# A change to a kernel

A Trainium2 kernel in Tile for eight cores. Each change is traced through the code before it is run; then its result is given, and at the end why.

## The inputs

From the reference program:

~~~python
kernel_name = 'mk_conv_seq_d2_conv_nchw64_dc40f8'
~~~

The reference program's inputs, by name, type and shape, before any split over the cores:

~~~text
x: bfloat16 [4, 64, 80, 80]
L0_conv_mask: bfloat16 [1, 1, 80, 80]
L1_conv_mask: bfloat16 [1, 1, 80, 80]
~~~

## The kernel

This version passes the check below.

~~~python
import numpy as np
import ml_dtypes
import concourse.bass as bass
import concourse.tile as tile
from concourse import mybir
from concourse.libnrt import PhysicalAddress, get_dma_mask_from_physical, logical_to_physical_core_id
from concourse.kernels.custom_comms.operand import DstId, remote_transfer
BF = mybir.dt.bfloat16
F32 = mybir.dt.float32
ACTF = mybir.ActivationFunctionType
ALU = mybir.AluOpType
AX = mybir.AxisListType
ET = mybir.EngineType
PSUM = bass.MemoryType.PSUM
W = 41
M0 = 42
FL = 1888
NT = 13
SC = 10.0
ESC = 1e-4
GRP = [list(range(8))]
CH = [(0, 7), (7, 14)]
SEGS = [[(0, 6), (6, 11)], [(0, 7), (7, 11)]]
XO = M0 + 42
def input_shard_spec():
    return {"x": ("core_a", None, None, None)}
def _tables():
    offs = [dy * W + dx for dy in (-1, 0, 1) for dx in (-1, 0, 1)]
    band = np.zeros((3, 128, 128), np.float32)
    for k in (-1, 0, 1):
        for m in range(128):
            for d in offs:
                r = m + d - 128 * k
                if 0 <= r < 128:
                    band[k + 1, r, m] = 1.0
    valid = np.zeros((128, 14), np.float32)
    for t in range(14):
        for p in range(128):
            y, x = divmod(128 * t + p, W)
            valid[p, t] = 0.0 if (y < 40 and x < 40) else -30000.0
    tri = np.zeros((128, 40), np.float32)
    for k in (-1, 0, 1):
        for m in range(40):
            if 0 <= m + k < 40:
                tri[m + k, m] = 1.0
    flags = np.zeros((8, 128, 1), np.float32)
    flags[3::4] = -30000.0
    return band, valid, flags, tri
def _route(arm, peers, per):
    ps = arm.pa.phys
    base = arm.logical - arm.logical % 8
    taken, res = 0, []
    for r in peers:
        pd = logical_to_physical_core_id(base + r, arm.node_id_4, trn_type="TRN2")
        free = get_dma_mask_from_physical(ps, pd) & ~taken
        mine = [e for e in range(16) if free >> e & 1][:per]
        assert len(mine) == per, (ps, pd, per)
        m = sum(1 << e for e in mine)
        taken |= m
        res.append((PhysicalAddress.from_phys(pd), m))
    return res
def _engines(arm, src, dst):
    base = arm.logical - arm.logical % 8
    a = logical_to_physical_core_id(base + src, arm.node_id_4, trn_type="TRN2")
    b = logical_to_physical_core_id(base + dst, arm.node_id_4, trn_type="TRN2")
    return bin(get_dma_mask_from_physical(a, b)).count("1")
def kernel(tc, ins, outs):
    nc = tc.nc
    x = ins["x"]
    out = outs[0]
    band_np, valid_np, flags_np, tri_np = _tables()
    d_id = nc.inline_tensor(np.eye(128).astype(ml_dtypes.bfloat16))
    d_cst = nc.inline_tensor(np.concatenate([valid_np, band_np[0], band_np[1], band_np[2], tri_np], axis=1).astype(np.float32))
    d_flag = nc.inline_tensor(flags_np.reshape(8 * 128, 1))
    pid = nc.partition_id()
    q = pid % 4
    with tc.tile_pool(name="const", bufs=1) as cp, \
         tc.tile_pool(name="img", bufs=1) as ip, \
         tc.tile_pool(name="small", bufs=2) as sp, tc.tile_pool(name="slow", bufs=1) as slp, \
         tc.tile_pool(name="pg", bufs=3, space=PSUM) as pg, \
         tc.tile_pool(name="po", bufs=1, space=PSUM) as po, \
         tc.tile_pool(name="pm", bufs=2, space=PSUM) as pm, \
         tc.manual_schedule():
        def rows41(ap, r0, n):
            return ap[:, M0 + W * r0: M0 + W * (r0 + n)].rearrange("p (a b) -> p a b", b=W)
        XX = ip.tile([128, 80, 80], BF, name="XX")
        YO = [XX, ip.tile([128, 80, 80], BF, name="XX2")]
        nc.sync.dma_start(XX[0:64, 0:40], x[0, :, 0:40, :])
        nc.scalar.dma_start(XX[0:64, 40:80], x[0, :, 40:80, :])
        nc.scalar.preload_act_table_set("natural_log_exp_and_others")
        identB = cp.tile([128, 128], BF, name="identB")
        nc.gpsimd.dma_start(identB[:], d_id[:, :])
        C = cp.tile([128, 438], F32, name="C")
        nc.gpsimd.dma_start(C[:], d_cst[:, :])
        mk = cp.tile([40, 2, 80], BF, name="mk")
        nc.sync.dma_start(mk[:, 0], ins["L0_conv_mask"][0, 0, 0:80:2, :])
        nc.sync.dma_start(mk[:, 1], ins["L1_conv_mask"][0, 0, 0:80:2, :])
        flag = cp.tile([128, 1], F32, name="flag")
        nc.gpsimd.dma_start(flag[:], d_flag[bass.ds(pid * 128, 128), :])
        VB = [C[:, 0:14]]
        tag = [0]
        bandF = [C[:, 14 + 128 * k:142 + 128 * k] for k in range(3)]
        PBs = [[ip.tile([128, FL], BF, name=f"PB{b}{v}") for v in range(2)] for b in range(2)]
        FFs = [ip.tile([128, 2, FL], BF, name=f"FF{b}") for b in range(2)]
        FRs = [ip.tile([128, 2, 1792], BF, name=f"FR{b}") for b in range(2)]
        bTs = [ip.tile([128, 14, 2, 128], BF, name=f"bT{b}") for b in range(2)]
        def segs(nm):
            return [[ip.tile([128, 14, r1 - r0, 42], BF, name=f"{nm}{b}{k}") for k, (r0, r1) in enumerate(SEGS[b])] for b in range(2)]
        As, Bs, Ds = segs("A"), segs("B"), segs("D")
        E_ = ip.tile([128, 14, SEGS[1][1][1] - SEGS[1][1][0], 42], BF, name="E")
        U_ = ip.tile([128, 14, SEGS[1][1][1] - SEGS[1][1][0], 42], BF, name="U")
        EX_ = ip.tile([128, 14, 42], BF, name="EX")
        Rs = [ip.tile([128, 11, 42], BF, name=f"R{b}") for b in range(2)]
        PLs = [ip.tile([128, 2, 451], BF, name=f"PL{b}") for b in range(2)]
        def zero_pb(e, b, v):
            P_ = PBs[b][v]
            e.memset(P_[:, 0:M0 + W], 0.0)
            e.memset(P_[:, M0 + 40 * W:FL], 0.0)
            c = 40 if v == 1 else 0
            e.memset(rows41(P_[:], 1, 39)[:, :, c:c + 1], 0.0)
        def zero_ff(e, b):
            e.memset(FFs[b][64:128, 0, FL - 1:FL], 0.0)
            e.memset(FFs[b][64:128, 1, FL - 41:FL], 0.0)
        zero_pb(nc.vector, 0, 1)
        zero_ff(nc.vector, 0)
        ones32 = cp.tile([128, 32], BF, name="ones32")
        nc.vector.memset(ones32[:], 1.0)
        o32 = cp.tile([128, 128], BF, name="o32")
        nc.vector.memset(o32[:], 0.125)
        zz = cp.tile([128, 480], BF, name="zz")
        nc.vector.memset(zz[:], 0.0)
        tiny = cp.tile([128, 1], F32, name="tiny")
        nc.vector.memset(tiny[:], 1e-20)
        zero_pb(nc.vector, 1, 1)
        zero_ff(nc.vector, 1)
        zero_pb(nc.gpsimd, 0, 0)
        zero_pb(nc.gpsimd, 1, 0)
        def zero_a(b):
            for k in range(2):
                nc.gpsimd.memset(As[b][k][:, :, :, 0:1], 0.0)
                nc.gpsimd.memset(As[b][k][:, :, :, 41:42], 0.0)
        def zero_n(b):
            nc.gpsimd.memset(Rs[b][:], 0.0)
            for k in range(2):
                nc.gpsimd.memset(Bs[b][k][0:41, 0], 0.0)
                nc.gpsimd.memset(Bs[b][k][:, 13], 0.0)
                nc.gpsimd.memset(Ds[b][k][0:1, 0], 0.0)
                for t0, _ in CH:
                    nc.gpsimd.memset(Ds[b][k][:, t0, 0, 0:1], 0.0)
            nc.gpsimd.memset(PLs[b][:], 0.0)
            if b:
                nc.gpsimd.memset(E_[:], 0.0)
                nc.gpsimd.memset(EX_[:], 0.0)
        def dei(eng, b, v, h, r0, n):
            P_ = PBs[b][v]
            eng(rows41(P_[64 * h:64 * h + 64], r0 + h, n)[:, :, (1 - v):(1 - v) + 40], XX[64 * b:64 * b + 64, 2 * r0 + h:2 * (r0 + n):2, (1 - v):80:2])
        xs = [None, None]
        nsl = [0]
        Zps = [None, None]
        def PF(b, dqs, early, ff0=nc.vector.tensor_copy):
            FF, FR, PB, bT = FFs[b], FRs[b], PBs[b], bTs[b]
            f = PB[1][0:64]
            dqs[0].dma_start(FF[64:128, 0, 0:FL - 1], PB[1][0:64, 1:FL])
            dqs[1].dma_start(FF[64:128, 1, 0:FL - W], PB[1][0:64, W:FL])
            dqs[2].dma_start(FR[0:64, 0, bass.ds(q * 410, 451)], PB[1][0:64, bass.ds(q * 410 + XO, 451)])
            if early:
                nc.gpsimd.tensor_copy(FF[0:64, 1], f)
            else:
                dqs[2].dma_start(FF[0:64, 1], f)
                dqs[2].dma_start(FR[0:64, 1], f[:, XO:XO + 1792])
            C2 = sp.tile([128, 16], F32, name="C2")
            nc.vector.memset(C2[:], 0.0)
            sq = sp.tile([128, 14, 64], F32, name="sq", bufs=1)
            pts = []
            for h in range(2):
                pt = pm.tile([128, 8, 128], BF, name="pt", tag="pm")
                pts.append(pt)
                lo, hi = 7 * h, 7 * h + 7
                for t in range(lo, hi):
                    nc.tensor.transpose(pt[:, t - lo, 0:64], PB[1][0:64, M0 + 128 * t:M0 + 128 * t + 128], identB[0:64, 0:64])
                nc.scalar.activation(sq[:, lo:hi], pt[:, 0:7, 0:64], ACTF.Square)
                if h == 1 and early:
                    nc.vector.tensor_copy(FF[0:64, 0], f)
                yield
            for h in range(2):
                lo, hi = 7 * h, 7 * h + 7
                nc.vector.reduce_sum(C2[:, 1 + lo:1 + hi], sq[:, lo:hi], axis=AX.X)
                nc.scalar.copy(bT[:, lo:hi, 1, 0:64], pts[h][:, 0:7, 0:64])
                yield
            pn = pm.tile([128, 512], F32, name="pn", tag="pm")
            for k in range(3):
                nc.tensor.matmul(pn[:, 0:14], bandF[k], C2[:, k:k + 14], start=(k == 0), stop=(k == 2))
            yield
            n2 = sp.tile([128, 14], F32, name="n2")
            nc.vector.tensor_scalar(n2[:], pn[:, 0:14], ESC * ESC, None, op0=ALU.max)
            y0 = sp.tile([128, 14], F32, name="y0")
            nc.scalar.activation(y0[:], n2[:], ACTF.Ln)
            nc.scalar.activation(y0[:], y0[:], ACTF.Exp, scale=-0.5)
            if early:
                nc.scalar.copy(FR[0:64, 1], f[:, XO:XO + 1792])
            else:
                ff0(FF[0:64, 0], f)
            yield
            ta = sp.tile([128, 14], F32, name="ta")
            nc.vector.scalar_tensor_tensor(ta[:], n2[:], -0.5, y0[:], op0=ALU.mult, op1=ALU.mult)
            nc.vector.tensor_tensor(ta[:], ta[:], y0[:], op=ALU.mult)
            nc.vector.scalar_tensor_tensor(y0[:], ta[:], 1.5, y0[:], op0=ALU.add, op1=ALU.mult)
            yield
            xn = sp.tile([128, 14], F32, name="xn")
            nc.vector.tensor_tensor(xn[:], n2[:], y0[:], op=ALU.mult)
            nsl[0] += 1
            sl = cp.tile([128, 14], F32, name=f"sl{nsl[0]}")
            xhl = sp.tile([128, 3, 2, 14], BF, name="xhl")
            nc.vector.tensor_copy(xhl[:, 1:3, 0], xn[:].unsqueeze(1).broadcast_to([128, 2, 14]))
            nc.vector.tensor_scalar(xhl[:, 0:3:2, 1], xn[:].unsqueeze(1).broadcast_to([128, 2, 14]), -1.0, None, op0=ALU.mult)
            nc.vector.tensor_tensor(xhl[:, 0, 0], xn[:], xhl[:, 1, 0], op=ALU.subtract)
            nc.vector.tensor_tensor(xhl[:, 1, 1], xhl[:, 1, 0], xn[:], op=ALU.subtract)
            nc.vector.tensor_scalar(sl[:], y0[:], SC, None, op0=ALU.mult)
            xs[b] = sl
            yield
            xp = pm.tile([84, 1024], BF, name="xp", tag="pm")
            nc.tensor.transpose(xp[:, 0:128], xhl[:].rearrange("p a b c -> p (a b c)"), identB[:])
            xr = sp.tile([84, 128], BF, name="xr")
            nc.vector.tensor_copy(xr[:], xp[:, 0:128])
            dqs[3].dma_start(FR[64:67].rearrange("r i (t f) -> r (i t) f", f=128), xr[:])
        def PR(b):
            PB, bT = PBs[b], bTs[b]
            for v in (1, 0):
                p0 = 64 if v else 0
                for h in range(2):
                    pt = pm.tile([128, 8, 128], BF, name="pt", tag="pm")
                    lo, hi = 7 * h, 7 * h + 7
                    for t in range(lo, hi):
                        nc.tensor.transpose(pt[:, t - lo, p0:128], PB[v][p0:128, M0 + 128 * t:M0 + 128 * t + 128], identB[p0:128, p0:128])
                    nc.scalar.copy(bT[:, lo:hi, v, p0:128], pt[:, 0:7, p0:128])
                    yield
        def zsum(b, s_, t0, t1):
            r0, r1 = SEGS[b][s_]
            n = 40 * (r1 - r0)
            for t in range(t0, t1):
                gq = t % 4
                nc.tensor.matmul(Zps[b][32 * gq:32 * gq + 32, 0:n].rearrange("p (a b) -> p a b", b=40), ones32[:], As[b][s_][:, t, :, 1:41], start=(t < 4), stop=(t >= 9), skip_group_check=True)
        def G(b, s_, pre=0):
            FF, FR, A = FFs[b], FRs[b], As[b][s_]
            r0, r1 = SEGS[b][s_]
            nr = r1 - r0
            def mv(i, off):
                a = FF[:, i, bass.ds(q * 410 + (M0 + off + W * r0), W * nr)]
                return a.rearrange("p (a b) -> p a b", b=W)[:, :, 0:40]
            Ps = {}
            def head(t):
                P = pg.tile([128, 512], F32, name="P")
                Pv = P[:, 0:40 * nr].rearrange("p (a b) -> p a b", b=40)
                for i, dy in enumerate((-1, 0, 1)):
                    off = dy * W - 1
                    nc.tensor.matmul(Pv, FF[:, 0, M0 + 128 * t + off:M0 + 128 * t + off + 128], mv(0, off), start=(i == 0), stop=False)
                off = -W + 1
                nc.tensor.matmul(Pv, FF[:, 1, M0 + 128 * t + off:M0 + 128 * t + off + 128], mv(1, off), start=False, stop=False)
                Ps[t] = Pv
            for t in range(pre):
                head(t)
                yield
            for t in range(NT):
                if t >= pre:
                    head(t)
                yield
                Pv = Ps.pop(t)
                nc.tensor.matmul(Pv, FR[0:67, 1, 128 * t:128 * t + 128], FR[0:67, 0, bass.ds(q * 410 + W * r0, W * nr)].rearrange("p (a b) -> p a b", b=W)[:, :, 0:40], start=False, stop=True)
                nc.scalar.activation(A[:, t, :, 1:41], Pv, ACTF.Exp, bias=VB[0][:, t:t + 1], scale=xs[b][:, t:t + 1])
                if t == 6:
                    Zps[b] = pg.tile([128, 512], F32, name="Zp", tag="z", bufs=1)
                if t in (6, 10):
                    zsum(b, s_, t - 6, t - 2)
                yield
        def N(b, s_, yq, wq, mq=None, ez=None):
            A, B, D, R = As[b][s_], Bs[b][s_], Ds[b][s_], Rs[b]
            mq = mq or nc.sync
            r0, r1 = SEGS[b][s_]
            nr = r1 - r0
            w = 20 * nr
            zsum(b, s_, 8, 13)
            nc.gpsimd.memset(A[:, 13], 0.0)
            yield
            Zh = sp.tile([128, 2 * w], BF, name=f"Zh{s_}")
            if ez is None:
                nc.scalar.copy(Zh[:], Zps[b][:, 0:2 * w])
            else:
                nc.vector.tensor_tensor(Zh[:], Zps[b][:, 0:2 * w], ez[:, 40 * r0:40 * r1], op=ALU.add)
            yield
            ZR = pm.tile([128, 512], F32, name="ZR", tag="pm")
            nc.tensor.matmul(ZR[:, 0:2 * w], o32[:], Zh[:], start=True, stop=True)
            yield
            Lz = sp.tile([128, 2 * w], F32, name=f"Lz{s_}")
            nc.scalar.activation(Lz[:], ZR[:, 0:2 * w], ACTF.Ln, bias=tiny[:])
            m = 2 * w - (40 if r1 == 11 else 0)
            nc.scalar.activation(R[:, r0:r0 + m // 40, 1:41], Lz[:, 0:m].rearrange("p (a b) -> p a b", b=40), ACTF.Exp, scale=-1.0)
            if r1 == 11:
                nc.scalar.activation(R[:, 10, 1:41], Lz[:, m:], ACTF.Exp, scale=-1.0, bias=flag[:])
            yield
            F = 42 * nr
            Af = A[:].rearrange("p t a b -> p (t a b)")
            Bf = B[:].rearrange("p t a b -> p (t a b)")
            Df = D[:].rearrange("p t a b -> p (t a b)")
            A3, B3, D3 = (z[:].rearrange("p t a b -> p t (a b)") for z in (A, B, D))
            Rf = R[:, r0:r1].rearrange("p a b -> p (a b)")
            for (t0, t1) in CH:
                t1 = min(t1, 13)
                nc.vector.tensor_tensor(A3[:, t0:t1], A3[:, t0:t1], Rf.unsqueeze(1).broadcast_to([128, t1 - t0, F]), op=ALU.mult)
                mq.dma_start(Bf[41:128, t0 * F:t1 * F], Af[0:87, t0 * F:t1 * F])
                yq.dma_start(Bf[0:41, (t0 + 1) * F:(t1 + 1) * F], Af[87:128, t0 * F:t1 * F])
                yield
            for (t0, t1) in CH:
                nc.vector.tensor_tensor(A3[:, t0:t1, 42:F], A3[:, t0:t1, 42:F], B3[:, t0:t1, 0:F - 42], op=ALU.add)
                if s_:
                    nc.vector.tensor_tensor(A[:, t0:t1, 0], A[:, t0:t1, 0], Bs[b][s_ - 1][:, t0:t1, SEGS[b][s_ - 1][1] - SEGS[b][s_ - 1][0] - 1], op=ALU.add)
                mq.dma_start(Df[1:128, t0 * F + 1:t1 * F], Af[0:127, t0 * F:t1 * F - 1])
                u1 = min(t1, 13)
                wq.dma_start(Df[0:1, (t0 + 1) * F + 1:(u1 + 1) * F], Af[127:128, t0 * F:u1 * F - 1])
                yield
            for (t0, t1) in CH:
                nc.vector.tensor_tensor(A[:, t0:t1, :, 1:42], A[:, t0:t1, :, 1:42], D[:, t0:t1, :, 1:42], op=ALU.add)
                yield
        def N1(b, s_, yq, wq):
            A, B, D = As[b][s_], Bs[b][s_], Ds[b][s_]
            r0, r1 = SEGS[b][s_]
            F = 42 * (r1 - r0)
            g = N(b, s_, None, None)
            for _ in range(3):
                next(g)
                yield
            Bl = Bs[b][s_ - 1]
            nl = Bl.shape[2] - 1
            nc.gpsimd.memset(D[:, 13], 0.0)
            next(g)
            nc.scalar.dma_start(EX_[1:128, :, 1:42], Bl[0:127, :, nl, 0:41])
            nc.gpsimd.dma_start(EX_[0:1, 1:14, 1:42], Bl[127:128, 0:13, nl, 0:41])
            yield
            Af, Bf, Df, Ef = (z[:].rearrange("p t a b -> p (t a b)") for z in (A, B, D, E_))
            A3 = A[:].rearrange("p t a b -> p t (a b)")
            Rf = Rs[b][:, r0:r1].rearrange("p a b -> p (a b)")
            for (t0, t1) in CH:
                t1 = min(t1, 13)
                nc.vector.tensor_tensor(A3[:, t0:t1], A3[:, t0:t1], Rf.unsqueeze(1).broadcast_to([128, t1 - t0, F]), op=ALU.mult)
                nc.sync.dma_start(Bf[41:128, t0 * F:t1 * F], Af[0:87, t0 * F:t1 * F])
                nc.gpsimd.dma_start(Bf[0:41, (t0 + 1) * F:(t1 + 1) * F], Af[87:128, t0 * F:t1 * F])
                nc.scalar.dma_start(Ef[42:128, t0 * F + 1:t1 * F], Af[0:86, t0 * F:t1 * F - 1])
                nc.gpsimd.dma_start(Ef[0:42, (t0 + 1) * F + 1:(t1 + 1) * F], Af[86:128, t0 * F:t1 * F - 1])
                nc.sync.dma_start(Df[1:128, t0 * F + 1:t1 * F], Af[0:127, t0 * F:t1 * F - 1])
                nc.scalar.dma_start(Df[0:1, (t0 + 1) * F + 1:(t1 + 1) * F], Af[127:128, t0 * F:t1 * F - 1])
                yield
            for (t0, t1) in CH:
                nc.vector.tensor_tensor(U_[:, t0:t1, 0], A[:, t0:t1, 0], Bl[:, t0:t1, nl], op=ALU.add)
                nc.vector.tensor_tensor(U_[:, t0:t1, 1:], A[:, t0:t1, 1:], B[:, t0:t1, 0:r1 - r0 - 1], op=ALU.add)
                yield
                nc.vector.tensor_tensor(D[:, t0:t1, 0, 1:42], D[:, t0:t1, 0, 1:42], EX_[:, t0:t1, 1:42], op=ALU.add)
                nc.vector.tensor_tensor(D[:, t0:t1, 1:, 1:42], D[:, t0:t1, 1:, 1:42], E_[:, t0:t1, 0:r1 - r0 - 1, 1:42], op=ALU.add)
                if t0 == 0:
                    nc.vector.tensor_tensor(U_[:, t0:t1, :, 1:42], U_[:, t0:t1, :, 1:42], D[:, t0:t1, :, 1:42], op=ALU.add)
                yield
        def GM1(b, s_, O):
            bT = bTs[b]
            r0, r1 = SEGS[b][s_]
            for i, (t0, t1) in enumerate(CH):
                for k, T in enumerate((U_, Ds[b][s_]) if i else (U_,)):
                    for t in range(t0, t1):
                        K = 128 if t < 13 else 17
                        for v in (0, 1):
                            nc.tensor.matmul(O[v][:, W * r0:W * r1].rearrange("p (a b) -> p a b", b=W), bT[0:K, t, v, :], T[0:K, t, :, 1:42], start=(t == 0 and k == 0), stop=(t == 13 and k == 1))
                    yield
        def GM(b, s_, O, vs):
            bT, A = bTs[b], As[b][s_]
            r0, r1 = SEGS[b][s_]
            for t in range(14):
                K = 128 if t < 13 else 17
                for v in vs:
                    nc.tensor.matmul(O[v][:, W * r0:W * r1].rearrange("p (a b) -> p a b", b=W), bT[0:K, t, v, :], A[0:K, t, :, 1:42], start=(t == 0), stop=(t == 13))
                yield
        def newO():
            return [po.tile([128, 512], F32, name=f"O{v}") for v in range(2)]
        def pl_copy(b, O, PL, v, s_, p0, p1, eng):
            c = 1 - v
            r0, r1 = SEGS[b][s_]
            src = O[v][p0:p1, W * r0:W * r1].rearrange("p (a b) -> p a b", b=W)[:, :, c:c + 40]
            dst = PL[p0:p1, v, W * r0:W * r1].rearrange("p (a b) -> p a b", b=W)[:, :, c:c + 40]
            if eng is nc.vector:
                eng.tensor_copy(dst, src)
            else:
                eng.copy(dst, src)
        def EX(b):
            PL, PB = PLs[b], PBs[b]
            O = newO()
            with tc.collective(replica_groups=GRP, shared_outs=[PB[0][:], PB[1][:]], sems=3, stream=("x", b, tag[0])) as cc:
                def send(k, s_, parts):
                    r0, r1 = SEGS[b][s_]
                    per = 4 // len(parts)
                    for arm in tc.SwitchCoreId([ET.Pool], n=512):
                        rank = arm.logical % 8
                        g, qq = rank // 4, rank % 4
                        rt = _route(arm, [4 * g + i for i in range(4)] * len(parts), per)
                        tr = []
                        for i, (v, h) in enumerate(parts):
                            j0 = max(r0, 1 if (h or qq) else 0)
                            j1 = min(r1, 10 if (qq == 3 and not h) else 11)
                            n = W * (j1 - j0)
                            o = M0 + W * (10 * qq + j0)
                            for pa, m in rt[4 * i:4 * i + 4]:
                                tr.append(remote_transfer(dst_ids=[DstId(rid=pa.rid, pnc=pa.pnc)], dma_engine_mask=m, remote_sem=cc.sems[k].sem, src=PL[64 * h:64 * h + 64, v, W * j0:W * j1], dst=PB[v][64 * h:64 * h + 64, o:o + n]))
                        cc.remote_dma_fused(tr)
                    return 4 * len(parts) * per
                yield
                yield from GM(b, 0, O, (1, 0))
                pl_copy(b, O, PL, 1, 0, 0, 128, nc.scalar)
                pl_copy(b, O, PL, 0, 0, 0, 128, nc.vector)
                n0 = send(0, 0, [(1, 0), (1, 1), (0, 0), (0, 1)])
                yield
                yield from GM(b, 1, O, (1,))
                pl_copy(b, O, PL, 1, 1, 0, 64, nc.scalar)
                n1 = send(1, 1, [(1, 0)])
                yield
                yield from GM(b, 1, O, (0,))
                pl_copy(b, O, PL, 1, 1, 64, 128, nc.vector)
                pl_copy(b, O, PL, 0, 1, 0, 128, nc.scalar)
                cc.wait_inc(cc.sems[0], n0, acquire=[PB[v][64 * h:64 * h + 64] for v, h in [(1, 0), (1, 1), (0, 0), (0, 1)]])
                cc.wait_inc(cc.sems[1], n1, acquire=[PB[1][0:64]])
                n2 = send(2, 1, [(1, 1), (0, 0), (0, 1)])
                yield
                cc.wait_inc(cc.sems[2], n2, acquire=[PB[v][64 * h:64 * h + 64] for v, h in [(1, 1), (0, 0), (0, 1)]])
                yield
        fcs = []
        def FC():
            with tc.collective(replica_groups=GRP, shared_outs=[YO[0][:], YO[1][:]], sems=4, stream=("f", tag[0])) as cc:
                fcs.append(cc)
                yield
            yield
        def FIN(b, gm1):
            O = newO()
            Y = sp.tile([64, 22, 80], BF, name="Y")
            OUT = YO[b][:].rearrange("p a c -> p (a c)")
            def ycopy(s_, O, es):
                r0, r1 = SEGS[b][s_]
                for v in range(2):
                    for h in range(2):
                        src = O[v][64 * h:64 * h + 64, W * r0:W * r1].rearrange("p (a b) -> p a b", b=W)[:, :, (1 - v):(1 - v) + 40]
                        es[v](Y[:, 2 * r0 + (1 - h):2 * r1:2, (1 - v):80:2], src)
            vc, ac = nc.vector.tensor_copy, nc.scalar.copy
            cc = fcs[-1]
            def send(s_):
                r0, r1 = SEGS[b][s_]
                for arm in tc.SwitchCoreId([ET.Pool], n=512):
                    rank = arm.logical % 8
                    g, qq = rank // 4, rank % 4
                    ((pa, m),) = _route(arm, [0], _engines(arm, rank, 0))
                    lo = max(2 * r0, 1 if qq == 0 else 2)
                    hi = min(2 * r1, 21 if qq == 3 else 22)
                    y0 = 20 * qq - 1 + lo
                    cc.remote_dma_fused([remote_transfer(dst_ids=[DstId(rid=pa.rid, pnc=pa.pnc)], dma_engine_mask=m, remote_sem=cc.sems[2 * b + s_].sem, src=Y[:].rearrange("p a b -> p (a b)")[:, lo * 80:hi * 80], dst=OUT[64 * g:64 * g + 64, y0 * 80:(y0 + hi - lo) * 80])])
            def cuts(z, s_):
                e = 2 * SEGS[b][0][1]
                if s_ == 0:
                    return [z.rearrange("p (q r) -> p q r", q=4)[:, :, 80:(e - 1) * 80], z[:, 0:80]]
                o = (e - 1) * 80
                return [z[:, o:o + 4800].rearrange("p (q r) -> p q r", q=3)[:, :, 0:(22 - e) * 80], z[:, o + 4800:]]
            def wait(s_):
                for arm in tc.SwitchCoreId([ET.Pool], n=512):
                    if arm.logical % 8 == 0:
                        cc.wait_inc(cc.sems[2 * b + s_], sum(_engines(arm, r, 0) for r in range(8)), acquire=cuts(OUT, s_))
            yield
            yield from GM(b, 0, O, (0, 1))
            ycopy(0, O, (ac, ac) if b else (vc, ac))
            send(0)
            yield
            O2 = [pg.tile([128, 512], F32, name="P") for _ in range(2)] if b else O
            yield from gm1(b, O2)
            ycopy(1, O2, (vc, ac) if b else (vc, vc))
            send(1)
            yield
            wait(0)
            store(b, 0, [nc.sync, nc.sync])
            wait(1)
            store(b, 1, [nc.sync, nc.sync])
            yield
        stored = {}
        def put_out(b, s_, g, eng, dst, src):
            ins_ = eng.dma_start(dst, src).ins
            if s_ == 0:
                stored.setdefault((b, g), []).append(ins_)
            else:
                for o_ in stored[b, g]:
                    tc.declare_no_dep(ins_, o_, reason="the two stores write different rows")
        def store(b, s_, engs):
            if s_ == 0:
                for g in range(2):
                    stored[b, g] = []
            e = 2 * SEGS[b][0][1]
            for g in range(2):
                src = YO[b][64 * g:64 * g + 64].rearrange("p a c -> p (a c)")
                dst = out[2 * g + b].rearrange("c a e -> c (a e)")
                if s_ == 0:
                    def cut(z):
                        return z.rearrange("p (q r) -> p q r", q=4)[:, :, 80:(e - 1) * 80]
                    put_out(b, s_, g, engs[g], cut(dst), cut(src))
                    put_out(b, s_, g, engs[g], dst[:, 0:80], src[:, 0:80])
                else:
                    o = (e - 1) * 80
                    def cut(z):
                        return z[:, o:o + 4800].rearrange("p (q r) -> p q r", q=3)[:, :, 0:(22 - e) * 80]
                    put_out(b, s_, g, engs[g], cut(dst), cut(src))
                    put_out(b, s_, g, engs[g], dst[:, o + 4800:], src[:, o + 4800:])
        def drain(g):
            for _ in g:
                pass
        def step(g, n=1):
            for _ in range(n):
                if next(g, 0) == 0:
                    return
        def weave(main, plan):
            i = 0
            for _ in main:
                for fn in plan.get(i, ()):
                    fn()
                i += 1
            for k in sorted(plan):
                if k >= i:
                    for fn in plan[k]:
                        fn()
        def adv(g, n=1):
            return lambda: step(g, n)
        nc.sync.dma_start(XX[64:128], x[1])
        dei(nc.vector.tensor_copy, 0, 1, 0, 0, 20)
        dei(nc.vector.tensor_copy, 0, 1, 0, 20, 20)
        mf = cp.tile([40, 2, 42], F32, name="mf")
        nc.gpsimd.memset(mf[:], 0.0)
        mb = cp.tile([40, 2, 40], F32, name="mb")
        ne = cp.tile([40, 2, 40], F32, name="ne")
        cnt = cp.tile([40, 2], F32, name="cnt")
        nm = cp.tile([128, 2], F32, name="nm")
        any_ = cp.tile([1, 1], F32, name="any")
        fl = cp.tile([1, 1], mybir.dt.int32, name="fl")
        ones_f = cp.tile([40, 128], F32, name="ones_f")
        nc.gpsimd.memset(ones_f[:], 1.0)
        def mask_a():
            nc.vector.tensor_copy(mf[:, :, 1:41], mk[:, :, 0:80:2])
            nc.vector.tensor_tensor(mb[:], mf[:, :, 0:40], mf[:, :, 1:41], op=ALU.add)
            nc.vector.tensor_tensor(mb[:], mb[:], mf[:, :, 2:42], op=ALU.add)
        def mask_s():
            ms = pg.tile([128, 512], F32, name="P")
            nc.tensor.matmul(ms[0:40, 0:80], C[0:40, 398:438], mb[:].rearrange("p a b -> p (a b)"), start=True, stop=True)
            return ms
        def mask_b(ms):
            nc.vector.tensor_scalar(ne[:].rearrange("p a b -> p (a b)"), ms[0:40, 0:80], 0.0, None, op0=ALU.not_equal)
            nc.vector.reduce_sum(cnt[:], ne[:], axis=AX.X)
        def mask_c():
            mn = pg.tile([128, 512], F32, name="P")
            nc.tensor.matmul(mn[:, 0:2], ones_f[:], cnt[:], start=True, stop=True)
            return mn
        def mask_d(mn):
            nc.vector.tensor_copy(nm[:], mn[:, 0:2])
            nc.vector.tensor_tensor(any_[:], nm[0:1, 0:1], nm[0:1, 1:2], op=ALU.add)
            nc.vector.tensor_scalar(fl[:], any_[:], 1.0, None, op0=ALU.min)
        pf0 = PF(0, [nc.sync, nc.sync, nc.sync, nc.sync], True)
        pf1 = PF(1, [nc.sync, nc.sync, nc.gpsimd, nc.sync], False)
        pr0 = PR(0)
        pr1 = PR(1)
        g00 = G(0, 0, 3)
        def warm(n):
            Q = pg.tile([128, 512], F32, name="P")
            for _ in range(n):
                nc.tensor.matmul(Q[:, 0:480], o32[:], zz[:], start=True, stop=True)
        mask_a()
        step(pf0, 2)
        ms = mask_s()
        step(pf0, 2)
        mask_b(ms)
        step(pf0)
        mn = mask_c()
        dei(nc.vector.tensor_copy, 1, 1, 0, 0, 40)
        step(pf0, 1)
        mask_d(mn)
        step(pf0, 1)
        drain(pf0)
        zero_a(0)
        zero_n(0)
        zero_a(1)
        zero_n(1)
        xs0 = xs[0]
        rv = nc.values_load(fl[0:1, 0:1], min_val=0, max_val=1)
        with tc.If(rv == 0) as cmp:
            NSTEP = [3, 4, 6, 7, 9, 12, 25, 28, 42, 45]
            def put(p, base, steps, fn):
                for o in steps:
                    p.setdefault(base + o, []).append(fn)
            def stream(segs, p):
                i = 0
                for gen in segs:
                    for _ in gen:
                        for fn in p.pop(i, ()):
                            fn()
                        i += 1
                for k in sorted(p):
                    for fn in p.pop(k):
                        fn()
            def chain(*gs):
                for g in gs:
                    yield from g
            def layer(b0_extra, b1_extra, nxt):
                pass
            S = nc.sync
            P_ = nc.gpsimd
            n00, n01 = N(0, 0, S, P_), N(0, 1, S, P_)
            n10, n11 = N(1, 0, S, S), N(1, 1, P_, S)
            ex0 = EX(0)
            step(g00, 3)
            p = {}
            put(p, 1, [0], lambda: dei(nc.vector.tensor_copy, 0, 1, 1, 0, 40))
            put(p, 4, [0], lambda: dei(nc.vector.tensor_copy, 0, 0, 0, 0, 40))
            put(p, 7, [0], lambda: dei(nc.vector.tensor_copy, 0, 0, 1, 0, 40))
            for k, (v, h) in enumerate([(1, 1), (0, 0), (0, 1)]):
                put(p, 12 + k, [0], lambda v=v, h=h: dei(nc.gpsimd.tensor_copy, 1, v, h, 0, 40))
            put(p, 10, [0, 2, 5, 7, 10, 13, 16, 18, 22], adv(pf1))
            put(p, 34, [0, 3, 6, 9], adv(pr0))
            put(p, 56, [0, 4, 8, 12], adv(pr1))
            put(p, 26, NSTEP, adv(n00))
            put(p, 52, NSTEP, adv(n01))
            put(p, 78, NSTEP, adv(n10))
            put(p, 74, range(16), adv(ex0))
            put(p, 40, [0], lambda: nc.gpsimd.memset(YO[1][:], 0.0))
            stream([g00, G(0, 1), G(1, 0), G(1, 1)], {k: v for k, v in p.items() if k < 104})
            drain(n01)
            pf0 = PF(0, [nc.sync, nc.sync, nc.gpsimd, nc.sync], False, nc.scalar.copy)
            ex1 = EX(1)
            step(n11, 2)
            step(ex0, 2)
            step(n11)
            step(ex0, 3)
            step(n10)
            step(ex0, 4)
            step(n11)
            step(ex0, 6)
            step(n11, 2)
            step(ex0, 15)
            step(pf0, 2)
            drain(ex0)
            step(pf0, 2)
            step(n10)
            step(pf0)
            step(ex1, 5)
            step(pf0)
            drain(n10)
            step(pf0)
            step(ex1, 4)
            step(pf0)
            step(n11)
            g00 = G(0, 0, 3)
            step(g00)
            drain(pf0)
            step(n11)
            step(g00, 2)
            step(ex1, 7)
            pf1 = PF(1, [nc.sync, nc.sync, nc.gpsimd, nc.sync], False)
            pr0 = PR(0)
            pr1 = PR(1)
            p = {}
            put(p, 0, [1, 2], adv(n11))
            put(p, 5, [0], adv(ex1, 15))
            put(p, 7, [0], adv(ex1, 17))
            put(p, 12, [0, 1, 2, 3, 5, 8, 10, 12, 14], adv(pf1))
            put(p, 28, [0, 2, 4, 6], adv(pr0))
            n00, n01 = N(0, 0, S, P_), N(0, 1, S, P_)
            n10, n11 = N(1, 0, S, P_), N1(1, 1, None, None)
            put(p, 26, NSTEP, adv(n00))
            put(p, 52, NSTEP, adv(n01))
            put(p, 78, NSTEP, adv(n10))
            put(p, 59, [0, 4, 8, 12], adv(pr1))
            f0 = FIN(0, lambda b, O: GM(b, 1, O, (0, 1)))
            fc = FC()
            put(p, 74, [0], adv(fc))
            put(p, 74, range(16), adv(f0))
            stream([g00, G(0, 1), G(1, 0), G(1, 1)], {k: v for k, v in p.items() if k < 104})
            drain(n01)
            drain(pr1)
            step(n11, 2)
            step(f0, 2)
            step(n11)
            step(f0, 3)
            step(n10)
            step(n11)
            step(f0, 9)
            step(n11, 2)
            step(f0)
            warm(9)
            drain(f0)
            drain(n10)
            f1 = FIN(1, lambda b, O: GM1(b, 1, O))
            step(n11, 4)
            step(f1, 16)
            drain(n11)
            drain(f1)
            drain(fc)
        with cmp.Else():
            tag[0] = 1
            xs[0] = xs0
            dmm = nc.dram_tensor("mm_rows", [2 * 1792], F32)
            padrow = slp.tile([1, 152], F32, name="padrow")
            nc.vector.memset(padrow[:], 0.0)
            mm = slp.tile([40, 2, 41], F32, name="mm")
            nc.vector.memset(mm[:], 0.0)
            nc.vector.tensor_scalar(mm[:, :, 0:40], ne[:], -1.0, 1.0, op0=ALU.mult, op1=ALU.add)
            identF = slp.tile([128, 128], F32, name="identF")
            nc.vector.tensor_copy(identF[:], identB[:])
            wm = slp.tile([128, 128], BF, name="wm")
            nc.vector.memset(wm[0:64], 0.0)
            nc.vector.memset(wm[64:128], -10.0)
            mms, vbs, pbs = [], [], []
            for k in range(2):
                row = dmm[1792 * k:1792 * k + 1792]
                nc.sync.dma_start(row[1640:1792].rearrange("(o f) -> o f", o=1), padrow[:])
                nc.sync.dma_start(row[0:1640].rearrange("(y x) -> y x", x=41), mm[:, k])
                mrow = slp.tile([14, 128], F32, name="mrow")
                nc.sync.dma_start(mrow[:], row.rearrange("(t f) -> t f", f=128))
                mp = pm.tile([128, 512], F32, name="mp", tag="pm")
                nc.tensor.matmul(mp[:, 0:14], mrow[:], identF[0:14, 0:14], start=True, stop=True)
                mcol = cp.tile([128, 14], F32, name=f"mcol{k}")
                nc.vector.tensor_copy(mcol[:], mp[:, 0:14])
                vb = cp.tile([128, 14], F32, name=f"vb{k}")
                nc.vector.tensor_scalar(vb[:], mcol[:], 30000.0, -30000.0, op0=ALU.mult, op1=ALU.add)
                mms.append(mcol)
                vbs.append(vb)
            def SM(b, k):
                FF, FR = FFs[b], FRs[b]
                slm = slp.tile([128, 14], F32, name="slm")
                nc.vector.tensor_tensor(slm[:], xs[b][:], mms[k][:], op=ALU.mult)
                run = slp.tile([128, 440], F32, name="run")
                nc.vector.memset(run[:], -30000.0)
                def mv(i, off):
                    a = FF[:, i, bass.ds(q * 410 + (M0 + off), W * 11)]
                    return a.rearrange("p (a b) -> p a b", b=W)[:, :, 0:40]
                for t in range(NT):
                    P = pg.tile([128, 512], F32, name="P")
                    Pv = P[:, 0:440].rearrange("p (a b) -> p a b", b=40)
                    for i, dy in enumerate((-1, 0, 1)):
                        off = dy * W - 1
                        nc.tensor.matmul(Pv, FF[:, 0, M0 + 128 * t + off:M0 + 128 * t + off + 128], mv(0, off), start=(i == 0), stop=False)
                    off = -W + 1
                    nc.tensor.matmul(Pv, FF[:, 1, M0 + 128 * t + off:M0 + 128 * t + off + 128], mv(1, off), start=False, stop=True)
                    ts = slp.tile([128, 440], F32, name="ts")
                    nc.vector.tensor_scalar(ts[:], P[:, 0:440], slm[:, t:t + 1], C[:, t:t + 1], op0=ALU.mult, op1=ALU.add)
                    nc.vector.tensor_tensor(run[:], run[:], ts[:], op=ALU.max)
                mx = slp.tile([40, 11], F32, name="mx")
                for j in range(11):
                    tp = pm.tile([128, 512], F32, name="tp", tag="pm")
                    nc.tensor.matmul(tp[0:40, 0:128], run[:, 40 * j:40 * j + 40], identF[:], start=True, stop=True)
                    nc.vector.reduce_max(mx[:, j:j + 1], tp[0:40, 0:128], axis=AX.X)
                nc.vector.tensor_scalar(mx[:], mx[:], 0.1, None, op0=ALU.mult)
                hl = slp.tile([40, 3, 11], BF, name="hl")
                nc.vector.tensor_copy(hl[:, 1:3], mx[:].unsqueeze(1).broadcast_to([40, 2, 11]))
                nc.vector.tensor_tensor(hl[:, 0], mx[:], hl[:, 1], op=ALU.subtract)
                hp = pm.tile([33, 1024], BF, name="hp", tag="pm")
                nc.tensor.transpose(hp[:, 0:40], hl[:].rearrange("p a b -> p (a b)"), identB[0:40, 0:40])
                hr = slp.tile([33, 41], BF, name="hr")
                nc.vector.memset(hr[:], 0.0)
                nc.vector.tensor_copy(hr[:, 0:40], hp[:, 0:40])
                nc.sync.dma_start(FR[64:67, 0, bass.ds(q * 410, 451)].rearrange("r (j c) -> r j c", c=41), hr[:])
                ep = pm.tile([128, 512], F32, name="ep", tag="pm")
                nc.tensor.matmul(ep[:, 0:440].rearrange("p (a b) -> p a b", b=40), wm[0:66, :], FR[0:66, 0, bass.ds(q * 410, 451)].rearrange("p (a b) -> p a b", b=W)[:, :, 0:40], start=True, stop=True)
                ez = slp.tile([128, 440], F32, name="ez")
                nc.scalar.activation(ez[:], ep[:, 0:440], ACTF.Exp)
                nc.vector.tensor_scalar(ez[:], ez[:], nm[:, k:k + 1], 0.25, op0=ALU.mult, op1=ALU.mult)
                return ez
            for v, h in ((1, 1), (0, 0), (0, 1)):
                for b in range(2):
                    dei(nc.vector.tensor_copy, b, v, h, 0, 40)
            nc.gpsimd.memset(YO[1][:], 0.0)
            fc = FC()
            for k in range(2):
                VB[0] = vbs[k][:]
                if k:
                    step(fc)
                for b in range(2):
                    if k or b:
                        drain(PF(b, [nc.sync] * 4, False))
                    drain(PR(b))
                    ez = SM(b, k)
                    for s_ in range(2):
                        drain(G(b, s_))
                        drain(N(b, s_, nc.sync, nc.sync, None, ez))
                for b in range(2):
                    drain(FIN(b, lambda b, O: GM(b, 1, O, (0, 1))) if k else EX(b))
            drain(fc)
~~~

## The check

Each version is built for the chip and then run in the instruction-level simulator with its race detector on. The run must end, and the outputs must be finite and agree with the reference within bounds. A version can fail by a data race, a semaphore race, a deadlock, NaN or inf, wrong values, a read of memory that it has not written, or a refusal by the build. The simulator fills memory that was never written with NaN and refuses most reads of bytes that still belong to an earlier tile. Tile gives a tile its slot at its first write; tiles of one tag take their slots in the order in which the code first writes them, while other ready work may be reordered; a deadlock over slots is found when the kernel is built. The race detector takes semaphore waits and drains, with what follows from them, as order. Queue order serves between TensorE's matmuls and transposes, except in the row-tile case below; on another engine it does not order a compute instruction's write after an earlier compute instruction's read, whatever the distance. It also counts as data races, when nothing orders them, two engines on one PSUM bank and 32-partition quadrant, reads included; two matmuls from different row tiles of one tiling mode into one bank and quadrant; and two Pool instructions in which different Q7 cores both read or both write the same 16 partitions, the cores being counted from each operand's start partition. A wait on an engine's compute instruction covers its earlier compute instructions. Most reads of SBUF or PSUM bytes last written under another tensor's name are refused, padding included.

## Change 1, to the kernel above

~~~diff
--- before.py
+++ after.py
@@ -476,6 +476,7 @@
             yield
             wait(0)
             store(b, 0, [nc.sync, nc.sync])
+            yield
             wait(1)
             store(b, 1, [nc.sync, nc.sync])
             yield
@@ -585,7 +586,7 @@
         xs0 = xs[0]
         rv = nc.values_load(fl[0:1, 0:1], min_val=0, max_val=1)
         with tc.If(rv == 0) as cmp:
-            NSTEP = [3, 4, 6, 7, 9, 12, 25, 28, 42, 45]
+            NFAST = [3, 4, 6, 7, 9, 12, 25, 28, 31, 34]
             def put(p, base, steps, fn):
                 for o in steps:
                     p.setdefault(base + o, []).append(fn)
@@ -619,75 +620,64 @@
             put(p, 10, [0, 2, 5, 7, 10, 13, 16, 18, 22], adv(pf1))
             put(p, 34, [0, 3, 6, 9], adv(pr0))
             put(p, 56, [0, 4, 8, 12], adv(pr1))
-            put(p, 26, NSTEP, adv(n00))
-            put(p, 52, NSTEP, adv(n01))
-            put(p, 78, NSTEP, adv(n10))
-            put(p, 74, range(16), adv(ex0))
+            put(p, 26, NFAST, adv(n00))
+            put(p, 52, [3, 4, 6, 7, 9, 12, 20, 22, 26, 28], adv(n01))
+            put(p, 78, [3, 4, 6, 7, 9, 12, 22, 25], adv(n10))
+            put(p, 60, [0], adv(ex0))
+            put(p, 62, range(14), adv(ex0))
+            put(p, 76, [0], adv(ex0))
+            put(p, 82, [0], adv(ex0, 15))
+            put(p, 83, range(7), adv(ex0, 2))
+            put(p, 90, [0], adv(ex0))
             put(p, 40, [0], lambda: nc.gpsimd.memset(YO[1][:], 0.0))
+            pf0 = PF(0, [nc.sync, nc.sync, nc.gpsimd, nc.sync], False, nc.scalar.copy)
+            put(p, 92, [0, 1, 3, 4, 7, 9, 11], adv(pf0))
             stream([g00, G(0, 1), G(1, 0), G(1, 1)], {k: v for k, v in p.items() if k < 104})
             drain(n01)
-            pf0 = PF(0, [nc.sync, nc.sync, nc.gpsimd, nc.sync], False, nc.scalar.copy)
             ex1 = EX(1)
             step(n11, 2)
-            step(ex0, 2)
-            step(n11)
-            step(ex0, 3)
-            step(n10)
-            step(ex0, 4)
-            step(n11)
-            step(ex0, 6)
-            step(n11, 2)
-            step(ex0, 15)
-            step(pf0, 2)
-            drain(ex0)
-            step(pf0, 2)
-            step(n10)
-            step(pf0)
-            step(ex1, 5)
-            step(pf0)
-            drain(n10)
-            step(pf0)
-            step(ex1, 4)
             step(pf0)
             step(n11)
             g00 = G(0, 0, 3)
             step(g00)
+            step(n11)
             drain(pf0)
-            step(n11)
+            step(n11, 2)
+            drain(ex0)
             step(g00, 2)
-            step(ex1, 7)
+            step(ex1)
             pf1 = PF(1, [nc.sync, nc.sync, nc.gpsimd, nc.sync], False)
             pr0 = PR(0)
             pr1 = PR(1)
             p = {}
-            put(p, 0, [1, 2], adv(n11))
-            put(p, 5, [0], adv(ex1, 15))
-            put(p, 7, [0], adv(ex1, 17))
-            put(p, 12, [0, 1, 2, 3, 5, 8, 10, 12, 14], adv(pf1))
-            put(p, 28, [0, 2, 4, 6], adv(pr0))
+            put(p, 0, [1, 3], adv(n10))
+            put(p, 5, range(7), adv(ex1, 2))
+            put(p, 12, [0], adv(ex1))
+            put(p, 6, [0, 3, 11, 14], adv(n11))
+            put(p, 22, [0], adv(ex1, 15))
+            put(p, 23, range(7), adv(ex1, 2))
+            put(p, 30, [0, 10, 11], adv(ex1))
+            put(p, 35, [0, 1, 3, 4, 6, 8, 10, 12, 14], adv(pf1))
+            put(p, 50, [0, 2, 4, 6], adv(pr0))
             n00, n01 = N(0, 0, S, P_), N(0, 1, S, P_)
             n10, n11 = N(1, 0, S, P_), N1(1, 1, None, None)
-            put(p, 26, NSTEP, adv(n00))
-            put(p, 52, NSTEP, adv(n01))
-            put(p, 78, NSTEP, adv(n10))
-            put(p, 59, [0, 4, 8, 12], adv(pr1))
+            put(p, 26, NFAST, adv(n00))
+            put(p, 52, [3, 4, 6, 7, 9, 12, 20, 22, 26, 28], adv(n01))
+            put(p, 78, [3, 4, 6, 7, 9, 12, 22, 25], adv(n10))
+            put(p, 61, [0, 4, 8, 12], adv(pr1))
             f0 = FIN(0, lambda b, O: GM(b, 1, O, (0, 1)))
             fc = FC()
-            put(p, 74, [0], adv(fc))
-            put(p, 74, range(16), adv(f0))
+            put(p, 60, [0], adv(fc))
+            put(p, 60, [0], adv(f0))
+            put(p, 62, range(15), adv(f0))
+            put(p, 80, range(15), adv(f0))
+            put(p, 96, [0], adv(f0))
             stream([g00, G(0, 1), G(1, 0), G(1, 1)], {k: v for k, v in p.items() if k < 104})
             drain(n01)
             drain(pr1)
+            step(n11, 3)
+            step(n11)
             step(n11, 2)
-            step(f0, 2)
-            step(n11)
-            step(f0, 3)
-            step(n10)
-            step(n11)
-            step(f0, 9)
-            step(n11, 2)
-            step(f0)
-            warm(9)
             drain(f0)
             drain(n10)
             f1 = FIN(1, lambda b, O: GM1(b, 1, O))
~~~

### Trace

1. Hunks in order.
   - `FIN`: a `yield` between `store(b, 0, ...)` and `wait(1)`. Touches `cc.sems[2*b]`, `cc.sems[2*b+1]`, `YO`, `out`.
   - `NSTEP` becomes `NFAST`, with last offsets 31 and 34.
   - Layer 1 plan: the steps of `n00`, `n01`, `n10` and `ex0` are respaced, and `pf0` moves into the stream. Touches A/B/D, `O0`/`O1` (pool `po`), tag `pm`, PB[0], FF/FR/bT[0].
   - Layer 1 tail: steps of `n11`, `pf0`, `g00`, `ex0`, `ex1` are reordered.
   - Layer 2 plan: old `n10`, old `n11` and `ex1` finish inside the stream; `pf1` starts at 35, `pr0` at 50, `pr1` at 61, `fc` and `f0` at 60.
   - Layer 2 tail: `n11` steps are contiguous before `drain(f0)`; `warm(9)` is gone.

2. Stream length. `g00` has had its 3 `pre` steps, and each G then yields 2 per t for NT = 13, so 26. G(0,0) covers indices 0-25, G(0,1) 26-51, G(1,0) 52-77, G(1,1) 78-103. `NFAST` serves `n00` in both layers; no `NSTEP` use remains in the printed code.

3. N yields 1 (zsum), 2 (Zh), 3 (ZR), 4 (R), 5-6, 7-8, 9-10. Layer 1 `n00` runs at 29, 30, 32, 33, 35, 38, 51, 54, 57, 60, ten steps. `n01` runs at 55, 56, 58, 59, 61, 64, 72, 74, 78, 80, ten steps. Its step 7 at 72 reads `Bs[b][s_ - 1]`, filled by `n00` at 35 and 38. `n10` runs at 81, 82, 84, 85, 87, 90, 100, 103, eight steps; two are owed.

4. EX yields: 1 (entry), 2-15 (GM seg 0), 16 (send 0), 17-30, 31 (send 1), 32-45, 46 (waits 0 and 1, send 2), 47 (wait 2). `ex0`: 60 gives 1, 62-75 give 2-15, 76 gives 16, 82 with 15 gives 31, 83-89 with two each give 45, 90 gives 46. Does GM read an unfinished A? Segment 0 is read from 62, after `n00` at 60. Segment 1 is read from 82, after `n01` at 80. Both close.

5. Does `pf0` at 92 read PB[0] before the remote data has arrived? It reads `PB[1][0:64]` only, through `f`, the transposes and the dqs DMAs. Index 90 executed `cc.wait_inc(cc.sems[0], ...)` and `cc.wait_inc(cc.sems[1], n1, acquire=[PB[1][0:64]])`, which are both segments of part (1,0). Sem 2 brings (1,1), (0,0), (0,1), on other partitions or in the other tile. `pf0` may therefore finish before `drain(ex0)`.

6. Is something that `pf0` overwrites still needed? FF[0] and FR[0] were last read by G(0,1), ended at 51. bT[0] was last read by GM at 89, and `pf0` writes it at 95 and 96. `xs[0]` is replaced, while G(1,1) uses `xs[1]`. Nothing is lost.

7. Slots of tag `pm` (bufs=2). PF holds two `pt` tiles from step 1 to step 4; a third `pm` tile with its reader in that window would close a cycle. Layer 1: `pf0` holds them from 92 to 96; `n10` has ZR at 84, read at 85; no PR runs there. `pn` is written at 99 and read at 101. In the tail, `step(pf0)` is step 8, `n11` step 3 takes ZR, `n11` step 4 reads it, then `drain(pf0)` takes `xp`. Layer 2: `pf1` runs at 35, 36, 38, 39, 41, 43, 45, 47, 49 and holds the pair from 35 to 39. `n00` has ZR at 32, read at 33; its 35 and 38 are multiplies and DMAs. `pr0` starts at 50, `n01` has ZR at 58, `pr1` runs at 61, 65, 69, 73, `n10` has ZR at 84. No overlap deadlocks.

8. Pool `pg`: three heads of the new `g00` are live before the stream (1 + 2 steps) and three slots exist; all earlier P tiles have had their reads. head(0) reads FF[0], complete at `pf0` step 6 (index 101). FR row 64-66 is written in `drain(pf0)`, ahead of the closing matmul. Tag `z`: `n11` reads `Zps[1]` in its step 2, before layer 2's t == 6 allocates the next.

9. Owed steps. `adv(n10)` and `adv(n11)` bind the generators when called, before `n10, n11` are reassigned, so the old ones move. Old `n10` ends at 1 and 3. Old `n11` has had 2+1+1+2 = 6 steps, then runs at 6, 9, 17, 20, ten in all. `ex1` had one step; 5-11 give 14 (to 15), 12 gives 16, 22 gives 31, 23-29 give 45, 30 gives 46, 40 gives 47, 41 ends it. GM(1,0) starts at 5, after `n10` at 3; GM(1,1) at 22, after `n11` at 20.

10. Is `pf1` at 35 early? Sems 0 and 1 were waited at 30, and it reads `PB[1][0:64]` only. It overwrites bT[1] at 38-39, after GM's last read at 29. It ends at 49, and G(1,0) starts at 52. `pr1` at 61 follows wait 2 at 40. `pr0` ends at 56, and FIN's GM reads bT[0] from 62.

11. Collective entry. `ex0` enters at 60; local readers of PB[0] ended with `pr0` at 43. `ex1` enters after `drain(ex0)`, and layer 1's `pr1` ended at 68 of the earlier stream. `fc` enters at 60 after `ex1` exited at 41; XX was last read by the dei copies, and YO[1] was zeroed at 40 of layer 1. `fc` is listed before `f0`, so `fcs[-1]` is the new one.

12. Can the Pool waits cycle across cores? Each core issues sends 0 and 1 before its waits at `ex0` step 46, and those sends rest on GM results that use no later peer data. Send 2 precedes wait 2. For FIN, send(0) at 76 and send(1) at 94 precede wait(0) at 96. No cycle.

13. `f0`: 60 is step 1, 62-75 GM, 76 send(0), 80-93 GM segment 1, 94 send(1), 96 wait(0) and store 0, `drain(f0)` wait(1). `n01` ends at 80 and is listed ahead of `f0` in that index. The new yield lets only `n10` and `n11` work fall between; none touches YO or `out`. Store 0 stays behind its own wait and store 1 behind its own.

14. Layer 2 tail. N1 also has ten steps: 3+1+2 = 6 before `drain(f0)`. `Bl` was filled by `n10` at 87 and 90, ahead of the EX_ DMA. `drain(n10)` precedes `f1`, whose 16 steps reach only segment 0 and send(0); after `drain(n11)` GM1 reads U_ and D complete. `O0`/`O1` pass from `f0` to `f1` after the ycopy reads. `warm` wrote a tile that nobody reads, so its removal is free.

15. Weighing. The riskiest access is `pf0` reading PB[0] at 92 while send 2 is outstanding; the two waits at 90 and the disjoint partitions close it. The second is the `pm` pair, closed by the index lists. No fault remains, so the forecast is a pass; what is left is how the unseen collective code treats long overlap.

Verdict before the run: it passes the check (chance of passing: 86 in 100).

### Result

The version passed the check.

## Why change 1 passed

A near version deadlocked:

~~~text
concourse.bass_interp.DeadlockException: Deadlock detected!
Tile ZR_4411 (needed by I-4412, InstMatmult from kernel.py::291) is waiting for a slot of tag 'pm' of pool 'pm' (bufs=2); all of that tag's slots are held by pt_4388, pt_4402.
If the tiles on a line above must be live at the same time, raise bufs= for their tag or give some of them another tag.
Core 0, ins I-4413, InstMatmult from kernel.py::268 deadlocked waiting for instruction I-4412, InstMatmult from kernel.py::291 to start in instruction I-4413
Core 0, ins I-4414, InstActivation from kernel.py::269 deadlocked waiting for instruction I-4413, InstMatmult from kernel.py::268 to complete in instruction I-4414
[cut]
~~~

From that version to this one:

~~~diff
--- before.py
+++ after.py
@@ -622,5 +622,5 @@
             put(p, 56, [0, 4, 8, 12], adv(pr1))
             put(p, 26, NFAST, adv(n00))
-            put(p, 52, NFAST, adv(n01))
+            put(p, 52, [3, 4, 6, 7, 9, 12, 20, 22, 26, 28], adv(n01))
             put(p, 78, [3, 4, 6, 7, 9, 12, 22, 25], adv(n10))
             put(p, 60, [0], adv(ex0))
@@ -658,10 +658,10 @@
             put(p, 23, range(7), adv(ex1, 2))
             put(p, 30, [0, 10, 11], adv(ex1))
-            put(p, 31, [0, 1, 3, 4, 7, 10, 12, 14, 16], adv(pf1))
+            put(p, 35, [0, 1, 3, 4, 6, 8, 10, 12, 14], adv(pf1))
             put(p, 50, [0, 2, 4, 6], adv(pr0))
             n00, n01 = N(0, 0, S, P_), N(0, 1, S, P_)
             n10, n11 = N(1, 0, S, P_), N1(1, 1, None, None)
             put(p, 26, NFAST, adv(n00))
-            put(p, 52, NFAST, adv(n01))
+            put(p, 52, [3, 4, 6, 7, 9, 12, 20, 22, 26, 28], adv(n01))
             put(p, 78, [3, 4, 6, 7, 9, 12, 22, 25], adv(n10))
             put(p, 61, [0, 4, 8, 12], adv(pr1))
~~~

The narrowest place is tag `pm`, two slots. `PF` fills both with `pt` tiles in its steps 1 and 2 and frees them by the reads in steps 3 and 4, the last being `nc.scalar.copy(bT[:, lo:hi, 1, 0:64], ...)`. Between step 2's `pt` and step 3's copy of `pts[0]` both slots are taken, so another `pm` tile first written there has to wait for that copy, and the build deadlocks if the copy stands on ScalarE behind work that needs the waiting matmul. In layer 2 `put(p, 35, [0, 1, 3, 4, ...], adv(pf1))` puts the four steps at 35, 36, 38, 39, while `n00` writes `ZR` at 32 and reads it at 33. Its steps at 35 and 38 are multiplies and DMAs, and `pr0` starts at 50.

The near version had `pf1` at 31, 32, 34, 35, listed ahead of `n00`. Index 32 therefore wrote the second `pt` and then asked for `ZR`. The message says so: `ZR_4411` waits, with `pt_4388` and `pt_4402` holding the slots. A matmul, I-4413, waits for I-4412, and an activation, I-4414, waits for that matmul. Likely these are `G`'s closing matmul and its Exp; the Exp stands on ScalarE ahead of the copy that would free a `pt`. The message names the holders; that a slot comes back only after every access to its tile is how Tile generates releases.

Both hunks also respace `n01`. With `NFAST` it ended at 86 in each layer, while `ex0` reads segment 1 from 82 in layer 1 and `f0` from 80 in layer 2: likely wrong values, not run.

On a chip. No chip run of this version is shown, and a pass in the simulator leaves that open.

The trace in hindsight. The forecast was right. Step 7 decided it: it set `ZR` at 32 and 33 against the pair at 35 to 39. Its "from step 1 to step 4" is too wide: both slots are held only from step 2's `pt` to step 3's copy, so a third tile written and read between steps 1 and 2, or after step 3, closes no cycle by itself. Step 12 is false in "Can the Pool waits cycle" as far as it takes `cc.wait_inc` for a Pool wait: by default it executes nothing and holds no engine; later accesses to the `acquire=` buffers wait. Step 5's "Index 90 executed" is wrong in the same way, since that index only declared the counts. The order that step 5 relies on still holds, because `pf0`'s reads of `PB[1][0:64]` come later in the code. Step 13 is false in "lets only `n10` and `n11` work fall between": indices 97 to 103 of `G(1,1)` run there too, touching neither `YO` nor `out`. The pass settles step 15's doubt about long overlap for the simulator only.

To carry over. When a stage that holds both slots of a two-slot tag is moved in an interleaving plan, list by index each tile of that tag from first write to last read, including the order of entries within one index.
